# A change to a kernel

A Trainium2 kernel in Tile. Each change is traced through the code before it is run; then its result is given, and at the end why.

## The inputs

From the reference program:

~~~python
kernel_name = 'mk_xattn_seq_d2_seqx_r2_b4c051'
~~~

The reference program's inputs, by name, type and shape:

~~~text
x: float32 [4, 1024, 512]
ctx_1024: float32 [4, 64, 512]
L0_xattn_Wq_s: float32 [16, 512, 32]
L0_xattn_bq_s: float32 [16, 32]
L0_xattn_Wk_s: float32 [16, 512, 32]
L0_xattn_bk_s: float32 [16, 32]
L0_xattn_Wv_s: float32 [16, 512, 32]
L0_xattn_bv_s: float32 [16, 32]
L0_xattn_W1: float32 [512, 512]
L0_xattn_b1: float32 [512]
L0_xattn_g1: float32 [512]
L0_xattn_be1: float32 [512]
L0_xattn_Wq_c: float32 [16, 512, 32]
L0_xattn_bq_c: float32 [16, 32]
L0_xattn_Wk_c: float32 [16, 512, 32]
L0_xattn_bk_c: float32 [16, 32]
L0_xattn_Wv_c: float32 [16, 512, 32]
L0_xattn_bv_c: float32 [16, 32]
L0_xattn_W2: float32 [512, 512]
L0_xattn_b2: float32 [512]
L0_xattn_g2: float32 [512]
L0_xattn_be2: float32 [512]
L0_xattn_g3: float32 [512]
L0_xattn_be3: float32 [512]
L0_xattn_Wf1: float32 [512, 2048]
L0_xattn_bf1: float32 [2048]
L0_xattn_Wf2: float32 [2048, 512]
L0_xattn_bf2: float32 [512]
L1_xattn_Wt: float32 [512, 512]
L1_xattn_bt: float32 [512]
L1_xattn_Wv: float32 [512, 512]
L1_xattn_bv: float32 [512]
L1_xattn_Wg: float32 [512, 1024]
L1_xattn_bg: float32 [512]
L1_xattn_gamma: float32 [512]
L1_xattn_beta: float32 [512]
~~~

## The kernel

This version passes the check below. Parts that the changes do not touch are left out, as marked.

~~~python
import math
from contextlib import ExitStack
import concourse.bass as bass
import concourse.tile as tile
from concourse import mybir
from concourse._compat import with_exitstack
from concourse.masks import make_identity
F32 = mybir.dt.float32
FR = mybir.dt.float32r
AF = mybir.ActivationFunctionType
ALU = mybir.AluOpType
AX = mybir.AxisListType
PSUM = bass.MemoryType.PSUM
DRAM = bass.MemoryType.DRAM
P = 128
B, T, C, H = 4, 1024, 512, 16
DH = C // H
S = 64
FF = 4 * C
NC = C // P
NF = FF // P
TG = 512
NJ = TG // P
NG = T // TG
NT = T // P
HG = P // DH
EPS = 1e-5
QSCALE = math.sqrt(DH)
# ... lines 29 to 31 left out
Z = {'eb0': ['st', 's', 'st'], 'eb1': ['s', 'st'], 'tn': 0, 'alf': 30, 'spf': 2, 'vo': 0, 'ring': 5, 'rq': 'scalar', 'pf': 30, 'gt': 0, 'ge': ['vector', 'scalar', 'gpsimd'], 'gw': 1, 'chain': [(0, 0), (0, 1)], 'wst': 1, 'p4f': 0.75, 'sp0': 1, 'a0': 1.5, 'dv1': [1, 3, 5, 7], 'sn': 0, 'stay2': 4, 'jm': 2, 'banks': ['tp', 'tp', 'mm', 'mm'], 'tail': 'g0 S g1 D t4 t5 g2 t6 t7 g3 g4 g5 g6 g7', 'za': [0, 0, 0, 0, 0, 0, 0, 1], 'ba': [0, 0, 0, 0, 0, 1, 1, 1], 'hp': 500, 'grp': 2, 'grp0': 0, 'lag': 1, 's': 4, 'f': 0, 'st': 3, 'av': 1, 'tpm': 's', 'den': 'st', 'main': 1.0, 'ahead0': 1.5, 'ahead1': 1.5, 'phi0': 10, 'phi1': 10, 'dv': [], 'mp': 2, 'ahead_l': 1.5, 'spread': 1, 'amg': 1, 'amt': 1, 'sa1': 1, 'w2l': 0, 'a2k': 16, 'a2': 5, 'a2s': 4, 'xp': 12, 'late': [0.38, 0.25, 0.12, 0.25], 'tpl': 6, 'fill': 1.0, 'so0': 10, 'so1': 20, 'so2': 0, 'den_at': 0, 'o3': [0, 3, 1, 2], 'o9': [0, 7, 1, 6, 2, 5, 4, 3], 'o5': [0, 5, 1, 4, 2, 3], 'o7': [0, 7, 2, 1, 3, 6, 4, 5], 'val': {(0, 1): (1, 0), (1, 1): (0, 1), (2, 0): (1, 1)}, 'lat': [0.2, 1.0, 0], 'pt': 7, 'per': 1, 'den_add': 'p', 'dve': 1}
COLS = ["bq_s", "bk_s", "bv_s", "g1", "be1", "g2", "be2", "bq_c", "bk_c", "g3", "be3", "bt", "bv1", "bf1"]
COL_AT = {name: NC * i for i, name in enumerate(COLS)}
NCOLS = NC * (len(COLS) - 1) + NF
ROWS = ["b1", "b2", "bv_c", "bf2", "gamma", "beta", "bg", "bv1"]
def raw(ap):
    return ap.bitcast(F32)
@with_exitstack
def decoder_then_fusion(ctx: ExitStack, tc: tile.TileContext, x, ctxT, cols, rows,
# ... lines 41 to 53 left out
    def split(hi, lo, src, uid, lo_eng=None):
        latest["hi"] = nc.scalar.copy(hi, src).ins
        (lo_eng or nc.vector).tensor_tensor(lo, src, hi, ALU.subtract)
    def split_biased(hi, lo, src, bias):
        nc.scalar.activation(hi, src, AF.Identity, bias=bias)
        nc.vector.scalar_tensor_tensor(lo, src, bias, hi, ALU.add, ALU.subtract)
    def load_split(pool, stage, w, name, sign=1.0, eng=None, tag="stage", width=C):
        k, n = w.shape[0] // P, w.shape[1]
        hi = pool.tile([P, k, n], FR, tag=f"{name}_hi", name=f"{name}_hi")
        lo = pool.tile([P, k, n], FR, tag=f"{name}_lo", name=f"{name}_lo")
        for c in range(k):
            for m in range(0, n, C):
                st = stage.tile([P, width], F32, tag=tag, name=f"st_{name}_{c}_{m}")[:, :C]
                (eng or nc.sync).dma_start(st, chunks(w)[:, c, m : m + C])
                at = slice(m, m + C)
                nc.scalar.activation(hi[:, c, at], st, AF.Copy, scale=sign)
                if sign == 1.0:
                    nc.vector.tensor_tensor(lo[:, c, at], st, hi[:, c, at], ALU.subtract)
                else:
                    nc.vector.scalar_tensor_tensor(lo[:, c, at], st, sign, hi[:, c, at],
                                                   ALU.mult, ALU.subtract)
        return hi, lo
    def products(ps, a, b, n_terms, a_at, b_at, begun=False):
        last = n_terms - 1
        for c in range(n_terms):
            for k, (i, j) in enumerate(((0, 0), (0, 1), (1, 0))):
                nc.tensor.matmul(ps, a_at(a[i], c), b_at(b[j], c), start=not begun and c == 0 and k == 0,
                                 stop=c == last and k == 2)
    def product_steps(psum_of, a, b, a_at, b_at, width, end):
        held = {}
        def step(c):
            if c == 0:
                held["ps"] = psum_of()
            for k, (i, j) in enumerate(((0, 0), (0, 1), (1, 0))):
                nc.tensor.matmul(held["ps"], a_at(a()[i], c), b_at(b()[j], c),
                                 start=c == 0 and k == 0, stop=c == NC - 1 and k == 2)
            if c == NC - 1:
                end(held["ps"])
        per = Z["per"]
        def steps(c):
            for i in range(c, c + per):
                step(i)
        return [(3 * width * per, lambda c=c: steps(c)) for c in range(0, NC, per)]
    def run(*streams, speed=None, sooner=None):
        speed = [v for v, s in zip(speed or [1.0] * len(streams), streams) if s]
        sooner = [v for v, s in zip(sooner or [0] * len(streams), streams) if s]
        streams = [s for s in streams if s]
        left = [sum(t for t, _ in s) or 1 for s in streams]
        total, at = list(left), [0] * len(streams)
        while any(i < len(s) for i, s in zip(at, streams)):
            k = min((k for k in range(len(streams)) if at[k] < len(streams[k])),
                    key=lambda k: (1 - left[k] / total[k]) / speed[k])
            t, f = streams[k][at[k]]
            if sooner[k]:
                with tc.high_priority(offset=sooner[k]):
                    f()
            else:
                f()
            left[k] -= t
            at[k] += 1
    def behind(*engines):
        stack = ExitStack()
        for eng in engines:
            last = next(i for i in reversed(nc.cur_bb.bb.instructions) if i.engine == eng.engine)
            stack.enter_context(tc.issue_after(last))
        return stack
    ident = const.tile([P, P], F32, tag="ident", name="ident")
    make_identity(nc, ident)
    ident_r = const.tile([P, P], FR, tag="ident_r", name="ident_r")
# ... lines 123 to 128 left out
    for i, name in enumerate(("bq_s", "bq_c")):
        nc.vector.tensor_scalar(nbq[:, i * NC : (i + 1) * NC],
                                colv[:, COL_AT[name] : COL_AT[name] + NC], -1.0, None, ALU.mult)
    def col(name, c):
        at = COL_AT[name] + c
        return colv[:, at : at + 1]
    latest = {}
    def moments(src, uid):
        stats = small.tile([P, nc.vector.BN_STATS_DIM], F32, tag="stats", name=f"stats_{uid}")
        nc.vector.bn_stats(stats, src)
# ... lines 139 to 142 left out
        latest["rstd"] = nc.gpsimd.tensor_tensor(rstd, rstd, neg_half, ALU.pow).ins
        return mv[:, 0:1], rstd
    def normalise(dst, src, uid):
        mean, rstd = moments(src, uid)
        nc.vector.tensor_scalar(dst, src, mean, rstd, ALU.subtract, ALU.mult)
    groups = [(b, n) for b in range(B) for n in range(NG)]
    def dram_tiles(name, keys, shape):
# ... lines 150 to 156 stand in the diff
    inv_dram = dram_tiles("invd", groups, [H, TG])
    tiles_all = [(b, i) for b in range(B) for i in range(NT)]
    x2_dram = dram_tiles("x2", tiles_all, [P, C])
    x3_dram = dram_tiles("x3", tiles_all, [P, C])
    wm_dram = dram.tile([P, 2, NC, C], F32, tag="wm_d", name="wm_d")
    side_dram = dram.tile([3, B, C], F32, tag="side_d", name="side_d")
    gate_bias_dram = dram.tile([1, C], F32, tag="gb_d", name="gb_d")
# ... lines 164 to 166 left out
    class Stream:
# ... lines 168 to 170 left out
        def fill(self):
            while len(self.tiles) < min(len(self.sources), self.used + self.slots):
                src = self.sources[len(self.tiles)]
                t = self.pool.tile([P, C], F32, tag="chunk", name=f"chunk_{len(self.tiles)}", bufs=self.slots)
                t = t[:, : src.shape[-1]]
                getattr(nc, Z["rq"]).dma_start(t, src)
# ... lines 177 to 182 left out
    def setup_sources():
# ... lines 184 to 186 left out
        side = every(chunks(WvT), wgv, wt)
        main = every(ct, chunks(Wk_c), chunks(Wv_c))
        return [w[:, c] for c in range(NC) for w in (wt, wgt)] + every(ct) + (side + main if Z["vo"] else main + side)
    def setup(psum, rows_pool, stream):
        held = {}
# ... lines 192 to 195 left out
        def halve(pool, name, tag, c):
            if c == 0:
                held[name] = [pool.tile([P, NC, C], FR, tag=f"{tag}{k}", name=f"{name}{k}") for k in range(2)]
            hi, lo = held[name]
            stream.take(lambda src: split(hi[:, c], lo[:, c], src, f"{name}_{c}"))
        def halve_small(name, src):
            shape = [P, NC, src.shape[-1]]
            parts = [rows_pool.tile(shape, FR, tag=f"{name}{k}", name=f"{name}{k}") for k in range(2)]
            nc.vector.tensor_copy(parts[0], src)
            nc.vector.tensor_tensor(parts[1], src, parts[0], ALU.subtract)
            held[name] = parts
        def put(ps, m, bias, dst, uid):
            out_row = rows_pool.tile([P, C], F32, tag="side", name=f"side_{uid}", bufs=2)
            if bias is None:
                nc.vector.tensor_copy(out_row[:m], ps[:m])
            else:
                nc.vector.tensor_tensor(out_row[:m], ps[:m], held[bias][:m], ALU.add)
            held[f"row_{uid}"] = out_row
            nc.sync.dma_start(dst, out_row[:m])
        def across(a, m, w, bias, dst, uid):
            return product_steps(lambda: psum(f"psp_{uid}")[:m], lambda: held[a], lambda: held[w],
                                 lambda t, c: t[:, c, :], lambda t, c: t[:, c, :], C,
                                 lambda ps: put(ps, m, bias, dst, uid))
        def across_raw(a, m, bias, dst, uid):
            def step(c):
                if c == 0:
                    held["ps"] = psum(f"psp_{uid}")[:m]
                stream.take(lambda w: nc.tensor.matmul(held["ps"], held[a][:, c, :], w, start=c == 0, stop=c == NC - 1))
                if c == NC - 1:
                    put(held["ps"], m, bias, dst, uid)
            return [(4 * C, lambda c=c: step(c)) for c in range(NC)]
        def matrix(pool):
            def loads():
# ... lines 229 to 235 left out
            def pool_context(c):
                stream.take(lambda src: nc.vector.tensor_reduce(
                    held["pooled"][:, c], src.rearrange("p (b s) -> p b s", s=S), AX.X, ALU.add))
                if c == NC - 1:
                    nc.vector.tensor_scalar(held["pooled"], held["pooled"], 1.0 / S, None, ALU.mult)
            def merged(ps, o):
                parts = [rows_pool.tile([P, C], FR, tag=f"wm{k}", name=f"wm{k}_{o}") for k in range(2)]
                split(parts[0], parts[1], ps, f"wm_{o}")
                for k in range(2):
                    nc.sync.dma_start(wm_dram[:, k, o], raw(parts[k]))
            steps = [(0, lambda c=c, name=name: halve(pool, name, name, c)) for c in range(NC) for name in ("wt", "wgt")]
            steps += [(0, loads)] + [(0, lambda c=c: pool_context(c)) for c in range(NC)]
# ... lines 248 to 252 left out
        def context(pool):
            def load_context(c):
                if c == 0:
                    held["kcT"] = pool.tile([P, NC, B * S], F32, tag="kcT", name="kcT_a")
                    held["ct"] = [pool.tile([P, NC, B * S], FR, tag=f"ct{k}", name=f"ct{k}") for k in range(2)]
                hi, lo = held["ct"]
                stream.take(lambda src: split(hi[:, c], lo[:, c], src, f"ct_{c}"))
            def keys(ps, g):
                nc.vector.tensor_scalar(held["kcT"][:, g], ps, col("bk_c", g), None, ALU.add)
# ... lines 262 to 277 left out
        def vision():
            def turn():
# ... lines 280 to 286 left out
            def constant():
                ps = psum("pag0")
                for c in range(NC):
                    nc.tensor.matmul(ps[:1, :B], col("bt", c), held["vpT"][:, c, :], start=c == 0,
# ... lines 291 to 294 left out
            steps = across_raw("pooled", B, "bv1", side_dram[0], "v") + [(16, turn)]
# ... lines 296 to 298 left out
    def self_attention(ph):
        QST, KST = 3, 4
        STACK_ORDER = ["qs2", "ks0", "ks1", "qs0", "qs1", "ks2", "ks3"]
        stacks = {}
        for w in STACK_ORDER:
            stk = ph.enter_context(tc.tile_pool(name=f"stk_{w}", reuse_waits="tile", bufs=1))
            stacks[w] = stk.tile([P, HG, TG], FR, tag=w, name=w)
# ... lines 306 to 319 left out
        xp = fronts_of.enter_context(tc.tile_pool(name="xp_a", reuse_waits="tile", bufs=4))
        xnp = fronts_of.enter_context(tc.tile_pool(name="xn_a", reuse_waits="tile", bufs=1))
        qkp = fronts_of.enter_context(tc.tile_pool(name="qk_a", reuse_waits="tile", bufs=2))
        early_banks, psum_count = list(Z["eb0"]), []
        def psum(name):
            kind = early_banks[len(psum_count) % len(early_banks)]
            psum_count.append(name)
# ... lines 327 to 335 left out
        ones = cst.tile([P, DH], F32, tag="ones", name="ones")
        nc.gpsimd.memset(ones, 1.0)
        KS, KM = 3 * DH, 3 * DH + 2
        q_stacks = [stacks[f"qs{i}"] for i in range(QST)]
        k_stacks = [stacks[f"ks{i}"] for i in range(KST)]
        def ones_rows():
            with tc.issue_after(latest["rstd"]):
                for t in k_stacks:
                    nc.gpsimd.memset(raw(t[KS:KM]), 1.0)
        AHEAD = 4
        LATENCY = Z["lat"]
        xn = {}
        def front(b, n):
            uid = f"s{b}_{n}"
            hs = []
            def load(j):
                i = n * NJ + j
                t = xp.tile([P, C], F32, tag="x", name=f"x_{b}_{i}")
                nc.sync.dma_start(t, x[b, i * P : (i + 1) * P, :])
                normalise(t, t, f"{uid}_{j}")
                hs.append(t)
            def turn(c):
                if c == 0:
                    xn[b, n] = [xnp.tile([P, NC, TG], FR, tag=f"xn{n}_{k}", name=f"xn{k}_{uid}") for k in range(2)]
                parts = xn[b, n]
                tp = psum(f"tpn_{uid}_{c}")
                for j, t in enumerate(hs):
                    nc.tensor.transpose(tp[:, j * P : (j + 1) * P], t[:, c * P : (c + 1) * P], ident)
                with tc.issue_after(latest["hi"]) if c and (b, n) in Z["chain"] else ExitStack():
                    nc.scalar.activation(tp, tp, AF.Identity, bias=col("be1", c), scale=col("g1", c))
                split(parts[0][:, c, :], parts[1][:, c, :], tp, f"{uid}_{c}")
            return [(0, lambda j=j: load(j)) for j in range(NJ)], [(TG, lambda c=c: turn(c)) for c in range(NC)]
# ... lines 368 to 374 left out
        def columns(tiles, n):
            at = [j for j, tile in enumerate(tiles) if tile // NJ == n]
            if not at:
                return None
            first = tiles[at[0]] % NJ
            return slice(at[0] * P, (at[-1] + 1) * P), slice(first * P, (first + len(at)) * P)
        sources = {"k": (Wk_s, 1.0), "q": (Wq_s, -1.0), "v": (Wv_s, 1.0)}
        slices = {}
        def weight_slice(which, i, w):
            t = wp.tile([P, 2, NC, w], FR, tag=f"w{w}", name=f"w{which}_{i}", bufs=None if w == P else 1)
            if (which, i) in slices:
                nc.sync.dma_start(raw(t), slices[which, i])
                return t
            src, sign = sources[which]
# ... lines 389 to 393 left out
            nc.sync.dma_start(st, chunks(src)[:, :, i * w : (i + 1) * w])
            nc.scalar.activation(t[:, 0], st, AF.Copy, scale=sign)
            nc.vector.scalar_tensor_tensor(t[:, 1], st, sign, t[:, 0], ALU.mult, ALU.subtract)
            slices[which, i] = dram.tile([P, 2, NC, w], F32, tag=f"w{which}{i}", name=f"w{which}{i}")
            nc.sync.dma_start(slices[which, i], raw(t))
            return t
        ws = {}
        def values(b, n, half):
# ... lines 402 to 409 left out
            for j in range(NJ):
                steps += product_steps(
                    lambda j=j: psum(f"pv_{b}_{n}_{half}_{j}")[:, : C // 2],
                    lambda: xn[b, n], lambda: [ws["v"][:, 0], ws["v"][:, 1]],
# ... lines 414 to 416 left out
        def project(b, n, g):
            steps = []
            for which, to in (("k", k_dram), ("q", q_dram)):
# ... lines 420 to 422 left out
                def end(ps, which=which, to=to):
                    parts = [qkp.tile([P, TG], FR, tag=f"part{k}", name=f"{which}{k}_{b}_{n}_{g}")
                             for k in range(2)]
                    bias = col("bk_s", g) if which == "k" else nbq[:, g : g + 1]
                    split_biased(parts[0], parts[1], ps, bias)
                    moves = [(to[b, n, g], slice(0, TG), slice(0, TG))] if which == "k" else [
                        (to[b, h, g], *shared) for h, tiles in enumerate(tiles_of(b, g))
# ... lines 430 to 437 stand in the diff
                    lambda which=which: [ws[which, g][:, 0], ws[which, g][:, 1]], lambda: xn[b, n],
                    lambda a, c: a[:, c, :], lambda a, c: a[:, c, :], TG, end)
            return steps
        units = [(b, g, h, tiles) for b in range(B) for g in range(NC) for h, tiles in enumerate(tiles_of(b, g))]
        order = list(range(KST))
        k_at, k_held, q_at, v_at, v_held = {}, [None] * KST, {}, {}, set()
# ... lines 444 to 449 stand in the diff
            for m, key in enumerate(keys_of(u)):
                if key in k_held:
                    slot = k_held.index(key)
# ... lines 453 to 462 stand in the diff
            if (b, g) not in v_at:
                v_at[b, g] = vp.tile([P, NT, P], F32, tag="v", name=f"v_{b}_{g}")
            new = [key[2] for key in keys_of(u) if key not in v_held]
            v_held.update(keys_of(u))
            if new:
# ... lines 468 to 476 stand in the diff
            def begin():
                held["top"] = small.tile([P, HG, NJ, NG], F32, tag="top", name=f"top_{u}", bufs=2)
                held["least"] = small.tile([P, HG, NJ], F32, tag="least", name=f"least_{u}", bufs=2)
            def width(tile, m):
                return min(TG, (tile + 1) * P - m * TG)
            def scores(r, j, m):
                w = width(tiles[j], m)
                sc = ps_s.tile([P, TG], F32, tag="s", name=f"s_{u}_{r}_{j}_{m}")
                nc.tensor.matmul(sc[:, :w], q_at[u][:KS, r, j * P : (j + 1) * P],
                                 k_at[u, m][:KS, r, :w], start=True, stop=True)
                far = tiles[j] >= NJ
                dst = held["top"][:, r, j, m : m + 1] if far else held["least"][:, r, j : j + 1]
                if m == tiles[j] // NJ:
                    nc.vector.tensor_tensor_reduce(sc[:, :w], sc[:, :w], mask[:, TG - w :],
                                                   1.0, TOP, ALU.add, ALU.min, dst)
                else:
                    nc.vector.tensor_reduce(dst, sc, AX.X, ALU.min)
            steps = [(0, begin)]
            for r in range(HG):
# ... lines 496 to 499 left out
        def put_maxima(u, top, least):
            tiles, qs = units[u][3], q_at[u]
            far = [j for j, tile in enumerate(tiles) if tile >= NJ]
            if far:
                nc.vector.tensor_reduce(least[:, :, far[0] :], top[:, :, far[0] :], AX.X, ALU.min)
            rows = HG * NJ
            tp = ps_of[Z["tpm"]][0].tile([rows, P], F32, tag=ps_of[Z["tpm"]][1], name=f"tpm_{u}")
            nc.tensor.transpose(tp, least.rearrange("p r j -> p (r j)"), ident)
            mT = [small.tile([rows, P], FR, tag=f"mT{k}", name=f"mT{k}_{u}", bufs=1) for k in range(2)]
            nc.vector.tensor_scalar(mT[0], tp, -1.0, None, ALU.mult)
            nc.vector.scalar_tensor_tensor(mT[1], tp, -1.0, mT[0], ALU.mult, ALU.subtract)
            for k in range(2):
                nc.scalar.dma_start(raw(qs[KS + k : KS + k + 1].rearrange("p r (j q) -> p (r j) q", q=P)),
                                    raw(mT[k]))
        def attend(u):
# ... lines 515 to 519 left out
            def exps(kb, r, m):
# ... lines 521 to 527 left out
                for i in range(m):
                    nc.tensor.matmul(st[:, i], k_at[u, kb // NJ][:KM, r + i, (kb % NJ) * P : (kb % NJ + 1) * P],
                                     q_at[u][:KM, r + i, c0:], start=True, stop=True)
                for i in range(0, m, 2):
                    k = min(m, 2)
                    at = (r + i) % 2
                    nc.scalar.activation(held[kb][(r + i) // 2][:, at : at + k, c0:], st[:, i : i + k], AF.Exp,
                                         scale=-QSCALE)
                done = r + m
                for i in range(HG // 2):
# ... lines 538 to 544 left out
            def weigh_all(kbs):
                if kbs[0] == order[0]:
                    held["av"] = ps_av.tile([P, TG], F32, tag="av", name=f"av_{u}")
                    todo = [(kb, r) for kb in kbs for r in range(HG)[::-1]]
                else:
                    todo = [(kb, r) for kb in kbs[::-1] for r in range(HG)[::-1]]
                if kbs[-1] == last:
                    todo = [(kb, r) for kb in sorted(kbs, key=lambda k: k == last) for r in range(HG)[::-1]]
                def one(kb, r):
                    c0 = first_col[kb]
                    return nc.tensor.matmul(held["av"][r * DH : (r + 1) * DH, c0:],
                                            v_at[b, g][:, kb, r * DH : (r + 1) * DH],
                                            held[kb][r // 2][:, r % 2, c0:], start=kb == order[0], stop=kb == last)
                if Z["hp"]:
                    lead = todo[0]
                    first = one(*lead).ins
                    with tc.issue_after(first), tc.high_priority(offset=Z["hp"]):
                        for at in todo[1:]:
                            one(*at)
                else:
                    for at in todo:
                        one(*at)
                for kb in kbs:
                    weigh(kb)
            def weigh(kb):
                c0 = first_col[kb]
                if kb != order[0]:
                    spare = u + Z["spf"] - len(units)
                    for i, (t, p) in enumerate(zip(held[0], held[kb])):
# ... lines 574 to 581 left out
            def sums():
                den = ps_of[Z["den"]][0].tile([P, TG], F32, tag=ps_of[Z["den"]][1], name=f"den_{u}")
                for r in range(HG)[::-1]:
                    nc.tensor.matmul(den[r * DH : (r + 1) * DH, :], ones, held[0][r // 2][:, r % 2, :],
# ... lines 586 to 588 left out
                for n in range(NG):
                    if shared := columns(tiles, n):
                        nc.sync.dma_start(den_dram[b, n][g * HG : (g + 1) * HG, shared[1]], dens[::DH, shared[0]])
# ... lines 592 to 594 left out
            due = {sum(len(a) for a in groups_of[: i + 1]) - 1 + Z["lag"]: a for i, a in enumerate(groups_of)}
            steps = []
            for i in range(len(order) + Z["lag"]):
                if i < len(order):
# ... lines 599 to 601 left out
                    steps += [(m * w, lambda kb=kb, r=r, m=m: exps(kb, r, m)) for r in range(0, HG, m)]
                if i in due:
                    kbs = due[i]
                    steps.append((4 * sum(TG - first_col[kb] for kb in kbs), lambda kbs=kbs: weigh_all(kbs)))
            return steps, [(5 * TG, sums)]
        pieces = []
        fronts = {at: front(*at) for at in groups}
        for b, g, n in [(b, g, n) for b in range(B) for g in range(NC) for n in range(NG)]:
# ... lines 610 to 623 left out
            pieces.append(piece)
        def loads(u, since):
            return [(0, lambda: load_stacks(u, since))]
        run(pieces[0])
        early_banks[:] = Z["eb1"]
        load_stacks(0, 0)
        run(maxima(0), pieces[1] + loads(1, 0), speed=(Z["sp0"], 1))
        k = int(len(pieces[AHEAD]) * Z["p4f"])
        pieces[AHEAD + 1] = pieces[AHEAD][k:] + pieces[AHEAD + 1]
        pieces[AHEAD] = pieces[2] + pieces[3] + loads(2, 0) + pieces[AHEAD][:k]
        early_banks[:] = ["s"]
        current = []
        def switch(name):
            def step():
                while current:
                    current.pop().__exit__(None, None, None)
                if name:
                    current.append(tc.tile_pool(name=name, bufs=1, reuse_waits="tile"))
                    step.pool = current[-1].__enter__()
            step.tile = lambda *a, **kw: step.pool.tile(*a, **kw)
            return step
        def late_steps():
            rows_pool = ph.enter_context(tc.tile_pool(name="rows_a", bufs=1, reuse_waits="tile"))
            matrix, context, vision = setup(psum, rows_pool, stream)
            steps = []
            parts = list(zip(("matrix", "context", None), (matrix, context, vision), LATENCY))
            for name, part, wait in [parts[i] for i in ((0, 2, 1) if Z["vo"] else (0, 1, 2))]:
# ... lines 651 to 664 left out
        begun = []
        before, first_late = [], len(units) - AHEAD
        for u in range(len(units)):
# ... lines 668 to 671 left out
            ahead, begun = begun, []
            if not ahead and u + 1 < len(units):
                ahead = maxima(u + 1)
            if u and u + 2 < len(units) and Z["phi%d" % n]:
                begun = maxima(u + 2)
                k = Z["phi%d" % n]
                first = begun[: k]
                first.insert(Z["tpl"], ahead.pop())
                ahead, begun = ahead + first, begun[k:]
# ... lines 681 to 695 left out
    def cross_attention(ph):
        def pool(name, bufs=1, **kw):
            return ph.enter_context(tc.tile_pool(name=f"{name}_x", bufs=bufs, reuse_waits="tile", **kw))
        w1p, rowp, hp, wqp, xnp, wts = pool("w1"), pool("row"), pool("hp", 4), pool("wq"), pool("xn"), pool("wts")
# ... lines 700 to 710 left out
        def parts_of(name, uid, bufs=1):
# ... lines 712 to 715 left out
        def self_parts(b, n):
            uid = f"x{b}_{n}"
            flat = "h (a t) -> (h a) t"
# ... lines 719 to 724 left out
            def divide(g):
                inv = avp.tile([P, TG], F32, tag="inv", name=f"inv_{uid}_{g}")
                src = inv_dram[b, n].rearrange("(g r) t -> g r t", r=HG)
# ... lines 728 to 736 left out
        def self_end(b, n):
# ... lines 738 to 752 left out
            def turn(c):
# ... lines 754 to 756 left out
                xn = held["xn"]
# ... lines 758 to 765 left out
            loads = [(0, lambda j=j: load(j)) for j in range(NJ)]
# ... lines 767 to 772 left out
            turns = [(TG, lambda c=c: turn(c)) for c in range(NC)]
# ... lines 774 to 780 left out
        def cross(b, n):
# ... lines 782 to 785 left out
            def spread_keys():
                for r in range(HG):
                    at = slice(r * DH, (r + 1) * DH)
                    block = [t[at, :, r * S : (r + 1) * S] for t in keys]
                    nc.vector.tensor_copy(block[0], kcT[at, :, b, :])
                    nc.vector.tensor_tensor(block[1], kcT[at, :, b, :], block[0], ALU.subtract)
            def scores(j, half):
                uid = f"c{b}_{n * NJ + j}_{half}"
                sc = ps_sc.tile([P, HH, S], F32, tag="sc", name=f"sc_{uid}")
                flat = sc.rearrange("p h s -> p (h s)")
                for k in range(2):
                    g = half * 2 + k
                    products(flat[:, k * HG * S : (k + 1) * HG * S], qT, keys, 1,
# ... lines 799 to 803 left out
                if half:
                    nc.vector.tensor_scalar(top, top, QSCALE, None, ALU.mult)
                    for h in range(HH):
                        nc.scalar.activation(pr[:, h], sc[:, h], AF.Exp, scale=-QSCALE,
                                             bias=top[:, h : h + 1], accum_out=den[:, h : h + 1])
                else:
                    nc.vector.tensor_tensor(pr, sc, top.unsqueeze(2).to_broadcast([P, HH, S]), ALU.subtract)
# ... lines 811 to 816 left out
            def turn(j, half):
# ... lines 818 to 825 left out
            def weigh(j, half):
# ... lines 827 to 830 left out
                for k in range(4)[::-1]:
                    m = half * 4 + k
                    r = (m % 2) * 2 * DH
                    nc.tensor.matmul(av[r : r + 2 * DH, (m // 2) * P : (m // 2 + 1) * P],
                                     vbd[:, b, m, :], pT[:, k, :], start=True, stop=True)
                if half:
                    ca = [ptp.tile([P, NC, P], FR, tag=f"ca{k}", name=f"ca{k}_{uid}", bufs=2)
                          for k in range(2)]
                    flat = [t.rearrange("p c q -> p (c q)") for t in ca]
                    split(flat[0], flat[1], av, uid)
# ... lines 841 to 852 left out
            for k in range(len(halves) + 5):
                if k < len(halves):
                    steps.append((3 * C, lambda at=halves[k]: scores(*at)))
                if 0 <= k - 2 < len(halves):
                    steps.append((2 * C, lambda at=halves[k - 2]: turn(*at)))
                if 0 <= k - 3 < len(halves):
                    steps.append((2 * C, lambda at=halves[k - 3]: weigh(*at)))
# ... lines 860 to 862 left out
        ends = [self_end(*at) for at in groups] + [([], [], [], [])] * 3
        run(ends[0][0] + ends[0][1])
        wqc = load_split(wqp, xp, Wq_c, "wqc", sign=-1.0, eng=nc.scalar, tag="x")
        if Z["a2"] >= 3:
            run(ends[1][0])
        kcT = wts.tile([P, NC, B, S], F32, tag="kcT", name="kcT")
        nc.sync.dma_start(kcT.rearrange("p c b s -> p (c b s)"), kc_dram)
        kbd = [[wts.tile([P, NC, HG * S], FR, tag=f"kbd{k}_{i}", name=f"kbd{k}_{i}") for k in range(2)]
               for i in range(2)]
        for pair in kbd:
            for t in pair:
                nc.gpsimd.memset(raw(t), 0.0)
        vbd = wts.tile([P, B, H // 2, 2 * DH], F32, tag="vbd", name="vbd")
        nc.gpsimd.memset(vbd, 0.0)
        for b in range(B):
            for k in range(2):
                src = vc_dram[b * S : (b + 1) * S, :].rearrange("s (n r d) -> s n r d", r=2, d=DH)
                nc.sync.dma_start(vbd[k * S : (k + 1) * S, b, :, k * DH : (k + 1) * DH], src[:, :, k, :])
        gate = ExitStack()
        k = Z["a2k"]
        run(ends[1][1][:k])
        if Z["a2"] == 5:
            run(ends[1][1][k:], ends[0][2])
            if Z["gt"] == 1:
                gate = behind(*(getattr(nc, e) for e in Z["ge"]))
            run(ends[0][3])
        else:
            run(ends[0][2] + ends[0][3], ends[1][1][k:])
        if Z["gt"] == 2:
            gate = behind(*(getattr(nc, e) for e in Z["ge"]))
        w2 = []
        def load_w2():
            w2.extend(load_split(wts, xp, W2, "w2", eng=nc.scalar, tag="x"))
        if Z["gw"]:
            with gate:
                load_w2()
                run(ends[2][0])
            run(ends[1][2])
        else:
            load_w2()
            with gate:
                run(ends[2][0])
            run(ends[1][2])
        for k, at in enumerate(groups):
            later = list(ends[k + 1][3]) + ends[k + 2][2]
            for i, step in enumerate(ends[k + 3][0]):
                later.insert(2 * i, step)
            steps = cross(*at)
            if k == 0 and Z["w2l"]:
                steps.insert(Z["w2l"], (0, load_w2))
            run(steps, ends[k + 2][1] + later, speed=(1.5,1.0))
    coupling = [const.tile([P, NT], F32, tag=f"coupling_{b}", name=f"coupling_{b}") for b in range(B)]
    gate_dram = dram_tiles("gd", tiles_all, [P, C])
    def feed_forward(ph):
        def pool(name, bufs=1, **kw):
            return ph.enter_context(tc.tile_pool(name=f"{name}_f", bufs=bufs, reuse_waits="tile", **kw))
        xp, xnp, gz, t512 = pool("xp", 4), pool("xn"), pool("gz", 4), pool("t512", 2)
# ... lines 920 to 931 left out
        kept_pools = {(w, f): pool(f"wf{w}_{f}") for f in range(NF) for w in (1, 2) if f < STAY[w]}
        wp = pool("w", 2)
        kept, slices = {}, {}
        def weight(which, f):
# ... lines 936 to 938 left out
            t = (kept_pools[which, f] if stay else wp).tile([P, 2, C], FR, tag=f"wf{which}", name=f"wf{which}_{f}")
            if (which, f) in slices:
                nc.sync.dma_start(raw(t), slices[which, f])
# ... lines 942 to 947 left out
            else:
                eng.dma_start(st, Wf2[f * P : (f + 1) * P, :])
            split(t[:, 0], t[:, 1], st, f"wf{which}_{f}")
            if stay:
                kept[which, f] = t
            else:
# ... lines 954 to 959 stand in the diff
            def load(j):
                t = xp.tile([P, C], F32, tag="x", name=f"h_{uid}_{j}")
                nc.sync.dma_start(t, x2_dram[b, n * NJ + j])
                normalise(t, t, f"{uid}_{j}")
# ... lines 964 to 971 stand in the diff
                    nc.tensor.transpose(tp[:, j * P : (j + 1) * P], t[:, c * P : (c + 1) * P], ident)
                nc.scalar.activation(tp, tp, AF.Identity, bias=col("be3", c), scale=col("g3", c))
                split(xn[0][:, c, :], xn[1][:, c, :], tp, f"{uid}_{c}")
            return ([(C, lambda j=j: load(j)) for j in range(NJ)],
                    [(TG, lambda c=c: turn(c)) for c in range(NC)], held)
        ys, early = {}, []
        def at_end(b):
# ... lines 979 to 985 stand in the diff
                if n == 0:
                    rows_at["agree"] = t512.tile([P, C], F32, tag="agree", name=f"agree_{b}", bufs=1)
                    nc.sync.dma_start(rows_at["agree"], side_dram[2, b : b + 1, :].to_broadcast([P, C]))
                for j in range(NJ):
                    y = xp.tile([P, C], F32, tag="y", name=f"y_{uid}_{j}", bufs=5)
                    nc.sync.dma_start(y, x2_dram[b, n * NJ + j])
# ... lines 992 to 1002 stand in the diff
                    w[1, f] = weight(1, f).rearrange("p k (c h) -> p k c h", c=NC)
                    w[2, f] = weight(2, f)
                return [(0, load)] + product_steps(
                    lambda: bank("mm", f"ph_{uid}_{f}"),
                    lambda: [w[1, f][:, 0], w[1, f][:, 1]], lambda: xn["xn"],
                    lambda w, c: w[:, c, :], lambda t, c: t[:, c, :], TG, lambda ps: hidden(ps, f))
            def second(f):
                def step(j):
                    if f == 0:
                        acc.append(ps_acc.tile([P, C], F32, tag="acc", name=f"acc_{uid}_{j}"))
                    last = f == NF - 1
                    with tc.issue_after(done[-1]) if done else ExitStack():
                        for m, (i0, i1) in enumerate(((0, 0), (0, 1), (1, 0))):
                            mm = nc.tensor.matmul(acc[j], held[f][i0][:, j * P : (j + 1) * P], w[2, f][:, i1],
                                                  start=f == 0 and m == 0, stop=last and m == 2)
                    if last:
                        if Z["jm"] and (b, n) == groups[-1]:
                            done.append(mm.ins)
                        end(j)
                return [(3 * C, lambda j=j: step(j)) for j in range(NJ)]
            def end(j):
                i = n * NJ + j
                y = ys[b, i]
# ... lines 1026 to 1045 stand in the diff
            for c in range(NC):
                nc.tensor.transpose(tp[:, c * P : (c + 1) * P], ys[b, i][:, c * P : (c + 1) * P], ident)
            split(*xT, tp.rearrange("p (c q) -> p c q", c=NC), uid)
        def gates(b, n):
            steps = []
            for j in range(NJ):
                i, held = n * NJ + j, {}
                uid = f"o{b}_{i}"
                def turn(i=i, held=held, uid=uid):
                    held["xT"] = [t2.tile([P, NC, P], FR, tag=f"xT{k}", name=f"xT{k}_{uid}", bufs=2)
                                  for k in range(2)]
                    turned(b, i, held["xT"])
                def end(ps, i=i, uid=uid):
                    gp = t2.tile([P, C], F32, tag="gp", name=f"gp_{uid}")
                    nc.vector.tensor_tensor(gp, ps, rows_at["gb"], ALU.add)
                    nc.sync.dma_start(gate_dram[b, i], gp)
                steps += [(2 * C, turn)] + product_steps(
# ... lines 1063 to 1065 left out
        def routing(b):
# ... lines 1067 to 1079 left out
            nc.scalar.activation(rw, cp, AF.Exp, bias=top, accum_out=den)
# ... lines 1081 to 1086 left out
            for k, name in enumerate(("vision", "vgate")):
                rows_at[name] = t2.tile([P, C], F32, tag=name, name=f"{name}_{b}")
# ... lines 1089 to 1095 left out
        def fuse(b, i, gate, g, z, z_eng=None, at_once=False, sooner=0):
# ... lines 1097 to 1104 left out
            nc.vector.scalar_tensor_tensor(g, g, mean, rows_at["gamma"], ALU.subtract, ALU.mult)
# ... lines 1106 to 1110 left out
            nc.sync.dma_start(out[b, i * P : (i + 1) * P, :], g)
        def finish():
            b = B - 1
            zs = []
            for i in range(NT - NJ):
                z = gz.tile([P, C], F32, tag="z", name=f"z_o{b}_{i}")
                nc.sync.dma_start(z, x3_dram[b, i])
# ... lines 1118 to 1124 stand in the diff
            def gate(i):
                kind = ["acc"] * NJ + Z["banks"]
                ps = ps_acc.tile([P, C], F32, tag="acc", name=f"pg_o{b}_{i}") if i < NJ else bank(kind[i], f"pg_o{b}_{i}")
                nc.tensor.matmul(ps, rows_at["ones_r"], rows_at["gb_r"], start=True, stop=False)
                products(ps, xTs[i], rows_at["wm"], NC, lambda t, c: t[:, c, :], lambda w, c: w[:, c, :], begun=True)
                gs[i] = ps
            behind = ExitStack()
            for item in Z["tail"].split():
                if item in "SD":
                    behind.close()
                    behind.enter_context(tc.issue_after(spread if item == "S" else summed))
                elif item[0] == "g":
                    gate(int(item[1]))
                else:
                    i = int(item[1])
                    turned(b, i, xTs[i])
            behind.close()
            for i in range(NT):
                g = (gz if i % 2 else xp).tile([P, C], F32, tag="g" if i % 2 else "x", name=f"g_o{b}_{i}")
                fuse(b, i, gs[i], g, zs[i], nc.vector if Z["za"][i] else nc.gpsimd, Z["ba"][i], Z["sn"])
        t2 = pool("t2")
# ... lines 1146 to 1154 stand in the diff
                nc.sync.dma_start(raw(rows_at["wm"][k]), wm_dram[:, k])
            rows_at["gamma"], rows_at["beta"] = load_row(t2, "gamma"), load_row(t2, "beta")
            rows_at["a0"] = t2.tile([P, B], F32, tag="a0", name="a0")
# ... lines 1158 to 1165 stand in the diff
            low = t2.tile([1, C], FR, tag="gbl", name="gbl")
            nc.vector.tensor_copy(gb[:1], rows_at["gb"][:1])
            nc.vector.tensor_tensor(low, rows_at["gb"][:1], gb[:1], ALU.subtract)
            nc.sync.dma_start(raw(gb[1:]), raw(low))
            rows_at["ones"] = t2.tile([P, P], F32, tag="ones", name="ones_g")
            nc.gpsimd.memset(rows_at["ones"], 1.0)
        constants()
        fused = []
        for k in range(1, len(groups) + 1):
# ... lines 1175 to 1182 stand in the diff
            if k == len(groups):
# ... lines 1184 to 1192 stand in the diff
_OUT = (B, T, C)
def kernel(**inputs):
    import numpy as np
    import concourse.bacc as bacc
    from concourse.bass_utils import run_bass_kernel_spmd as run
    a = {k: np.asarray(v) for k, v in inputs.items()}
# ... lines 1199 to 1204 left out
    arrays = {
# ... lines 1206 to 1208 left out
        "rows": np.stack([by_row[k].reshape(C) for k in ROWS]),
# ... lines 1210 to 1217 left out
    args = [nc.dram_tensor(k, v.shape, mybir.dt.from_np(v.dtype), kind="ExternalInput").ap()
            for k, v in arrays.items()]
    args.append(nc.dram_tensor("out_0", _OUT, F32, kind="ExternalOutput").ap())
    with tile.TileContext(nc, schedule_with_timeline_sim=True) as tc:
        decoder_then_fusion(tc, *args)
    r = run(nc, [arrays], core_ids=[0])
    return r.results[0]["out_0"]
~~~

## The check

Each version is built for the chip and then run in the instruction-level simulator with its race detector on. The run must end, and the outputs must be finite and agree with the reference within bounds. A version can fail by a data race, a semaphore race, a deadlock, NaN or inf, wrong values, a read of memory that it has not written, or a refusal by the build. The simulator fills memory that was never written with NaN and refuses most reads of bytes that still belong to an earlier tile. Tile gives a tile its slot at its first write; tiles of one tag take their slots in the order in which the code first writes them, while other ready work may be reordered; a deadlock over slots is found when the kernel is built.

## Change 1, to the kernel above

~~~diff
--- before.py
+++ after.py
@@ -150,7 +150,7 @@
         return {k: dram.tile(shape, F32, tag=f"{name}_{'_'.join(map(str, k))}",
                              name=f"{name}_{'_'.join(map(str, k))}") for k in keys}
     q_dram, k_dram = (dram_tiles(f"{w}d", [(b, n, g) for b, n in groups for g in range(NC)],
-                                 [2 * DH, HG * TG]) for w in "qk")
+                                 [2, P, TG]) for w in "qk")
     v_dram = dram_tiles("vd", [(b,) for b in range(B)], [P, NT, C])
     av_dram = dram_tiles("avd", [(b, n, g) for b, n in groups for g in range(NC)], [P, TG])
     den_dram = dram_tiles("dend", groups, [H, TG])
@@ -430,8 +430,7 @@
                         if (shared := columns(tiles, n))]
                     for dram_tile, at, src in moves:
                         for k in range(2):
-                            dst = dram_tile[k * DH : (k + 1) * DH].rearrange("d (r t) -> r d t", t=TG)
-                            nc.sync.dma_start(dst[:, :, at], raw(parts[k])[:, src])
+                            nc.sync.dma_start(dram_tile[k][:, at], raw(parts[k])[:, src])
                 steps.append((0, load))
                 steps += product_steps(
                     lambda which=which: psum(f"p{which}_{b}_{n}_{g}"),
@@ -444,6 +443,9 @@
         def keys_of(u):
             b, g, _, tiles = units[u]
             return [(b, g, m) for m in range(tiles[-1] // NJ + 1)]
+        def pile(stack, src, parts):
+            for i, k in enumerate(parts):
+                nc.sync.dma_start(raw(stack)[i * DH : (i + 1) * DH], src[k].rearrange("(r d) t -> d r t", d=DH))
         def load_stacks(u, since):
             b, g, h, _ = units[u]
             used = {k for w in range(since, u + 1) for k in keys_of(w)}
@@ -453,10 +455,7 @@
                 else:
                     slot = next(i for i in order if k_held[i] not in used)
                     k_held[slot] = key
-                    stack, src = raw(k_stacks[slot]), k_dram[b, m, g]
-                    flat = stack.rearrange("p r t -> p (r t)")
-                    nc.sync.dma_start(flat[DH : 3 * DH], src)
-                    nc.sync.dma_start(flat[:DH], src[:DH])
+                    pile(k_stacks[slot], k_dram[b, m, g], (0, 0, 1))
                 order.remove(slot)
                 order.append(slot)
                 k_at[u, m] = k_stacks[slot]
@@ -468,9 +467,7 @@
                 kbs = slice(new[0] * NJ, (new[-1] + 1) * NJ)
                 nc.sync.dma_start(v_at[b, g][:, kbs], v_dram[b,][:, kbs, g * P : (g + 1) * P])
             q_at[u] = q_stacks[u % len(q_stacks)]
-            flat = raw(q_at[u]).rearrange("p r t -> p (r t)")
-            nc.sync.dma_start(flat[: 2 * DH], q_dram[b, h, g])
-            nc.sync.dma_start(flat[2 * DH : 3 * DH], q_dram[b, h, g][:DH])
+            pile(q_at[u], q_dram[b, h, g], (0, 1, 0))
         def maxima(u):
             tiles = units[u][3]
             held = {}
@@ -954,6 +951,9 @@
                 slices[which, f] = dram.tile([P, 2, C], F32, tag=f"wf{which}d{f}", name=f"wf{which}d{f}")
                 nc.sync.dma_start(slices[which, f], raw(t))
             return t
+        def input_parts(n, name):
+            pool, tag = ((xnp, "xn"), (t2, "late"))[n]
+            return [pool.tile([P, NC, TG], FR, tag=f"{tag}{k}", name=f"{name}{k}") for k in range(2)]
         def front(b, n):
             uid = f"f{b}_{n}"
             hs, held = [], {}
@@ -964,8 +964,7 @@
                 hs.append(t)
             def turn(c):
                 if c == 0:
-                    held["xn"] = [xnp.tile([P, NC, TG], FR, tag=f"xn{k}", name=f"xn{k}_{uid}")
-                                  for k in range(2)]
+                    held["xn"] = input_parts(n, f"xn_{uid}_")
                 xn = held["xn"]
                 tp = psum_tp(f"tpn_{uid}_{c}")
                 for j, t in enumerate(hs):
@@ -979,7 +978,7 @@
             return b == B - 1
         def kept_tiles(b):
             return range(NT - NJ, NT) if at_end(b) else ()
-        def feed(b, n, xn, turns):
+        def feed(b, n, xn):
             uid = f"f{b}_{n}"
             held, w, acc, done = {}, {}, [], []
             def begin():
@@ -992,11 +991,9 @@
                     nc.gpsimd.tensor_tensor(y, y, bf2, ALU.add)
                     ys[b, n * NJ + j] = y
             def hidden(ps, f):
-                h = t512.tile([P, TG], F32, tag="hT", name=f"hT_{uid}_{f}")
-                nc.scalar.activation(h, ps, AF.Relu, bias=col("bf1", f))
+                nc.scalar.activation(ps, ps, AF.Relu, bias=col("bf1", f))
                 parts = [t512.tile([P, TG], FR, tag=f"hs{i}", name=f"hs{i}_{uid}_{f}") for i in range(2)]
-                nc.vector.tensor_copy(parts[0], h)
-                nc.vector.tensor_tensor(parts[1], h, parts[0], ALU.subtract)
+                split(parts[0], parts[1], ps, f"h_{uid}_{f}")
                 held[f] = parts
             def first(f):
                 def load():
@@ -1026,20 +1023,26 @@
                 nc.vector.tensor_tensor(y, acc[j], y, ALU.add)
                 if i not in kept_tiles(b):
                     nc.sync.dma_start(x3_dram[b, i], y)
-                junk = t512.tile([P, C], F32, tag="hT", name=f"junk_{uid}_{j}")
+                junk = t512.tile([P, C], F32, tag="junk", name=f"junk_{uid}_{j}")
                 nc.vector.tensor_tensor_reduce(junk, y, rows_at["agree"], 1.0, 0.0, ALU.mult, ALU.add,
                                                coupling[b][:, i : i + 1])
-            steps = [(0, begin)]
-            together = NF - (Z["jm"] if (b, n) == groups[-1] else 0)
-            for f in range(NF + 1):
-                if f < NF:
-                    steps += first(f)
-                if f == NF + Z["tn"]:
-                    steps += turns
-                if 0 < f <= together:
-                    steps += second(f - 1)
-            late = [second(f) for f in range(together, NF)]
-            return steps + [step for j in range(NJ) for step in [l[j] for l in late]]
+            def others(turns, ahead):
+                steps = [(0, begin)]
+                together = NF - (Z["jm"] if (b, n) == groups[-1] else 0)
+                turn_at = dict(zip(range(NF - NC - 1, NF - 1), turns))
+                def in_turn(step):
+                    with behind(nc.tensor):
+                        step()
+                for f in range(1, NF + 1):
+                    steps += first(f) if f < NF else ahead
+                    if f in turn_at:
+                        t, turn = turn_at[f]
+                        steps.append((t, lambda turn=turn: in_turn(turn)))
+                    if f <= together:
+                        steps += second(f - 1)
+                late = [second(f) for f in range(together, NF)]
+                return steps + [step for j in range(NJ) for step in [l[j] for l in late]]
+            return first(0), others
         def turned(b, i, xT):
             uid = f"o{b}_{i}"
             tp = bank("mm" if i in kept_tiles(b) else "tp", f"tp_{uid}")
@@ -1118,7 +1121,7 @@
                 zs.append(z)
             zs += [ys[b, i] for i in range(NT - NJ, NT)]
             spread, summed = routing(b)
-            late = [xnp.tile([P, NC, TG], FR, tag=f"xn{k}", name=f"xTl{k}") for k in range(2)]
+            late = input_parts(1, "xTl")
             at = [slice(j * P, (j + 1) * P) for j in range(NJ)]
             xTs = [[t[:, :, s] for t in early] for s in at] + [[t[:, :, s] for t in late] for s in at]
             gs = {}
@@ -1146,9 +1149,11 @@
         bf2 = load_row(t2, "bf2")
         loads, turns, xn = front(*groups[0])
         run(loads + turns)
-        loads, turns, xn_next = front(*groups[1])
-        run(feed(*groups[0], xn, turns), loads)
-        xn = xn_next
+        begun, others = feed(*groups[0], xn)
+        loads, turns, xn = front(*groups[1])
+        ahead, others_next = feed(*groups[1], xn)
+        run(begun + others(turns, ahead), loads, speed=(1.0, 2.0))
+        others = others_next
         def constants():
             rows_at["wm"] = [t2.tile([P, NC, C], FR, tag=f"wm{k}", name=f"wm{k}") for k in range(2)]
             for k in range(2):
@@ -1158,8 +1163,6 @@
             nc.sync.dma_start(rows_at["a0"], agree0_dram.to_broadcast([P, B]))
             rows_at["gb"] = t2.tile([P, C], F32, tag="gb", name="gb")
             nc.sync.dma_start(rows_at["gb"], gate_bias_dram.to_broadcast([P, C]))
-            for k in range(2):
-                early.append(t2.tile([P, NC, TG], FR, tag=f"early{k}", name=f"early{k}"))
             rows_at["ones_r"] = t2.tile([2, P], FR, tag="ones_r", name="ones_r")
             nc.gpsimd.memset(raw(rows_at["ones_r"]), 1.0)
             gb = rows_at["gb_r"] = t2.tile([2, C], FR, tag="gbr", name="gbr")
@@ -1175,8 +1178,9 @@
             b, n = groups[k - 1]
             side = gates(b, n)
             if k == len(groups) - 1:
-                side = [(2 * C, lambda i=i: turned(b, i, [t[:, :, i * P : (i + 1) * P] for t in early]))
-                        for i in range(NJ)]
+                side = [(0, lambda: early.extend(input_parts(0, "xTe")))]
+                side += [(2 * C, lambda i=i: turned(b, i, [t[:, :, i * P : (i + 1) * P] for t in early]))
+                         for i in range(NJ)]
             if n == NG - 1 and k < len(groups):
                 side.append((C, lambda b=b: routing(b)))
                 fused = [(2 * C, lambda b=b, i=i: fuse(b, i, *fetch(b, i))) for i in range(NT)]
@@ -1184,9 +1188,12 @@
                 finish()
                 break
             held_over, now, fused = ([], fused[:3], fused[3:]) if n == NG - 1 else (fused, [], [])
-            loads, turns, xn_next = front(*groups[k + 1]) if k + 1 < len(groups) else ([], [], None)
-            run(feed(*groups[k], xn, turns), held_over + loads + side + now, speed=(1.0, 1.3))
-            xn = xn_next
+            loads, turns, ahead, others_next = [], [], [], None
+            if k + 1 < len(groups):
+                loads, turns, xn = front(*groups[k + 1])
+                ahead, others_next = feed(*groups[k + 1], xn)
+            run(others(turns, ahead), held_over + loads + side + now, speed=(1.0, 1.3))
+            others = others_next
     for phase in (self_attention, cross_attention, feed_forward):
         with ExitStack() as ph:
             phase(ph)
~~~

### Trace

1. The hunks in order.
   - `dram_tiles` for q and k: shape `[2 * DH, HG * TG]` becomes `[2, P, TG]`.
   - `end` in `project`: the store goes to `dram_tile[k][:, at]`.
   - New `pile`; `load_stacks` uses it for k with (0, 0, 1) and for q with (0, 1, 0).
   - New `input_parts`: n = 0 gives tags xn0/xn1 in `xnp`, n = 1 gives late0/late1 in `t2`. `front` uses it.
   - `feed` loses `turns` and returns `first(0), others`.
   - `hidden` applies Relu in place in PSUM and then calls `split`. Tag hT goes; `junk` takes its own tag.
   - `others` places turns at f = 11 to 14 behind the last PE instruction, and the next group's `first(0)` at f = 16.
   - `finish` takes its late parts from `input_parts(1, ...)`; the early parts come from `input_parts(0, "xTe")` in a step of run 7, no longer from `constants`.
   - The driver builds the next `feed` one group ahead.

2. DRAM layout. Old size: 64 x 2048 floats; new: 2 x 128 x 512, the same 131072. A part has partition r*32+d and column t, so the store puts that value at [k][r*32+d, t]. `pile` reads `src[k].rearrange("(r d) t -> d r t", d=DH)`, giving [32, 4, 512] with entry (d, r, t) from row r*32+d. Its destination `raw(stack)[i * DH : (i + 1) * DH]` is [32, 4, 512] on partitions 32i to 32i+31. Head r, depth d and column t all agree.

3. Which half goes where? Old k: `flat[DH : 3 * DH]` took hi, lo and `flat[:DH]` took hi, so the blocks are hi, hi, lo; the new tuple (0, 0, 1) says the same. Old q: hi, lo, hi; the new tuple is (0, 1, 0). Partitions 96 and 97, the ones and maxima, stay untouched since i reaches 2 and ends at 96. Columns written are still `at` for all r, and loads still take all 512, so coverage is unchanged. Partitions come from dim 0 on the SBUF side, as the Trainium skill's DMA page demands. The removed `flat` and `stack` have no printed later use.

4. `hidden` legality. `nc.scalar.activation(ps, ps, AF.Relu, ...)` writes F32 to PSUM, a 4-byte dtype, which the Trainium skill's PSUM page allows ScalarE. `split` then does `nc.scalar.copy(hi, src)` and `tensor_tensor(lo, src, hi, subtract)`: one PSUM input, one SBUF input. That is within the limit of one PSUM tensor input per VectorE instruction. The ACT-to-ACT and ACT-to-DVE orders are dependencies on tracked tiles, so they get waits. Values: lo = relu − hi, as before. The bank is held until the subtract ends, then freed with nothing later needed.

5. Space. late0 and late1 are 4*512*4 = 8192 bytes each, 16384 together, in `t2`; early0 and early1 were the same and are gone. hT at [P, 512] F32 is replaced by junk at the same size and default bufs. The printed code has no other hT; growth is zero on what is printed.

6. Do all four loads precede a turn in code? `for j, t in enumerate(hs)` would silently transpose fewer tiles. Stream weights: a `first` is 4*3*512 = 6144, a `second` 6144, a turn 512. In run k the first stream totals 16*12288 + 2048 = 198656. The turn at f = 11 comes after 10*12288 + 6144 = 129024, a progress of 0.649. In run 0 the load stream moves at speed 2.0, so load 3 is picked once progress passes 0.75/2 = 0.375. In run 3 `held_over` is five fuses, 5120. With loads 2048 and gates counted from the printed steps as 28672, load 3 starts at 6656/35840 = 0.186, over 1.3 that is 0.143. Omitted gate steps could only change the denominator. Loads come well before 0.649.

7. xn slots (bufs 1 each). Group 0 uses xn. Run 0 turns fill late for (0,1). At f = 16 its `first(0)` reads late, after turn 3 at f = 14 in the same stream, so `xn["xn"]` exists. Run 1 feeds (0,1) from late while its turns fill xn for (1,0); the last xn reader, first(15) of (0,0), was traced in run 0. Run 2 refills late; its last reader was first(15) in run 1. Run 6 fills late for (3,1). Run 7 feeds from late; `input_parts(0, "xTe")` takes xn, whose last readers ran in run 6. `finish` takes late after group 7's first(15). Each tile is last used before its successor's first write in code order, so no cycle arises.

8. `early` is extended by the step of weight 0 standing before the four `turned` steps of the same stream; the list comprehension in each lambda is evaluated when the step runs. `finish` at k = 8 reads it later. `t2` is assigned before the first `front` call, so `input_parts(1, ...)` finds it.

9. Weight and hs slots at f = 16. `ahead` loads the next f = 0, whose printed `stay` path may keep it. If it needs wp (bufs 2), slots hold 14 and 15; second(14) ran at f = 15, so 14 is free before. hs0/hs1 (two slots by `t512`): live is 15, the new one takes 14's slot. For the last group `together` = 14: second(0..13) in the loop, 14 and 15 late by j, with no `ahead`. Those two hs pairs fit two slots. acc: the next group's second(0) at its f = 1 follows all `end(j)`.

10. Sequence of `first` and `second`. Begun gives f = 0; loop f = 1..15 gives first(f) then second(f−1), f = 16 gives ahead then second(15). Every f appears once. `begin` now comes before the first `second`, so y and agree exist before `end`. agree for batch b+1 is written at (b+1,0)'s `begin`, after the last `end` of (b,1).

11. `with behind(nc.tensor)`: which `behind`? The one named `behind = ExitStack()` is local to `finish`; `feed` resolves to the outer function. It takes the last tensor instruction of `nc.cur_bb.bb.instructions`; matmuls precede, so `next` finds one provided that list carries traced instructions. With 'gt' 0 no printed path has called it, so this stays a small unknown. The edges point from new transposes to an earlier instruction.

12. Can that edge close a slot cycle? The earlier PE instruction may be a gates step. Gates' turned j = 3 is at (5120+2048+21504)/35840/1.3 = 0.615 in run 3, before the turn at 0.649. It needs the previous group's y, tp and xT, none of which waits for a turn. Fuse steps could want x slots held by hs, but they feed no PE instruction here, and now the turns come sooner than at the old f = NF. `fetch` is left out, so its tags remain unseen; no cycle follows from printed lines.

13. Weighing: no fault was found. The riskiest new access is the reuse of tag late across groups and `finish`, closed by alternating n in `input_parts` with first(15) traced a whole run earlier. Residual risk lies in `behind` and in slots over omitted lines. The forecast is that the version passes.

Verdict before the run: it passes the check (chance of passing: 83 in 100).

### Result

The version passed the check. It also gave the right result on a Trainium2 chip.

## Why change 1 passed

A near version read memory that it had not written, or went out of bounds:

~~~text
RuntimeError: Attempt to read data for psum tensor tpn_f0_1_0_16692 (id: 1957) accessed memory that's potentially conflicting with
  - tpn_f0_0_2_16154 (line 924, id: 1939)
~~~

From that version to this one:

~~~diff
--- before.py
+++ after.py
@@ -1153,5 +1153,5 @@
         loads, turns, xn = front(*groups[1])
         ahead, others_next = feed(*groups[1], xn)
-        run(begun + others(turns, ahead), loads)
+        run(begun + others(turns, ahead), loads, speed=(1.0, 2.0))
         others = others_next
         def constants():
~~~

The weak place is run 0, where `turn` transposes only the tiles `for j, t in enumerate(hs)` finds in `hs`, but `nc.scalar.activation(tp, tp, AF.Identity, ...)` reads all of `tp`. `run` picks the stream with the smallest progress divided by speed.

There the first stream is 17 `first` and 16 `second` blocks of 6144 plus four turns of 512, 204800 in all. Turn 0 starts after 6144 + 10*12288 + 6144 = 135168, at 0.66. Load 3 starts when 0.75 divided by the load speed is passed: 0.375 with `speed=(1.0, 2.0)`, so all four tiles are in `hs`.

The near version has no `speed`. Load 3 then waits for 0.75, and turn 1, at 147968/204800 = 0.7225, is also early; turn 2, at 160768/204800 = 0.785, is not. Turn 0 of group (0, 1) fills three of four column blocks. The message names `tpn_f0_1_0`, conflicting with the earlier `tpn_f0_0_2`: that activation, the first reader of `tp` in `turn`, reads the unwritten block, whose bytes still belong to the older tile. The rule is the check's: most reads of bytes that still belong to an earlier tile are refused.

The trace in hindsight. The forecast was right. Step 6 decided it: it asked whether four loads precede a turn and closed that with speed 2.0.

One number there fails for run 0. "The turn at f = 11 comes after 10*12288 + 6144 = 129024, a progress of 0.649" leaves out `begun`; run 0 has 135168 of 204800, or 0.66. The 198656 total fits runs 1 to 6, which have 15 `first` blocks plus `ahead`. The conclusion stands, since 0.375 lies below both.

The pass settles the doubt of step 11 about `behind(nc.tensor)` and, for the build, the slot doubts of steps 9 and 12, which rested partly on left-out lines (`weight`, `fetch`). The gates total in step 6 also rests on partly left-out steps.

To carry over. When a change moves a consumer step earlier in one of two interleaved streams, and that step uses whatever a list holds so far, compute both streams' progress at that step for every run, including the first one with its extra steps, and check that the last producer is picked earlier.
